# A change to a kernel

A Trainium2 kernel in Tile. Each change is traced through the code before it is run; then its result is given, and at the end why.

## The inputs

From the reference program:

~~~python
kernel_name = 'mk_conv_seq_d2_conv_nchw64_a5f704'
~~~

The reference program's inputs, by name, type and shape:

~~~text
x: float32 [8, 64, 64, 64]
L0_conv_wq: float32 [64, 64]
L0_conv_bq: float32 [64]
L0_conv_wk: float32 [64, 64]
L0_conv_bk: float32 [64]
L0_conv_wv: float32 [64, 64]
L0_conv_bv: float32 [64]
L1_conv_move1: float32 [1, 64, 1, 1]
L1_conv_w1: float32 [64, 64, 1, 1]
L1_conv_cb1: float32 [64]
L1_conv_gamma1: float32 [64]
L1_conv_beta1: float32 [64]
L1_conv_rm1: float32 [64]
L1_conv_rv1: float32 [64]
L1_conv_move3: float32 [1, 64, 1, 1]
L1_conv_w3: float32 [64, 64, 3, 3]
L1_conv_cb3: float32 [64]
L1_conv_gamma3: float32 [64]
L1_conv_beta3: float32 [64]
L1_conv_rm3: float32 [64]
L1_conv_rv3: float32 [64]
L1_conv_move5: float32 [1, 64, 1, 1]
L1_conv_w5: float32 [64, 64, 5, 5]
L1_conv_cb5: float32 [64]
L1_conv_gamma5: float32 [64]
L1_conv_beta5: float32 [64]
L1_conv_rm5: float32 [64]
L1_conv_rv5: float32 [64]
L1_conv_gw: float32 [64, 16]
L1_conv_gb: float32 [64]
~~~

## The kernel

This version passes the check below. Parts that the changes do not touch are left out, as marked.

~~~python
from contextlib import ExitStack
import concourse.bass as bass
import concourse.tile as tile
from concourse import mybir
from concourse._compat import with_exitstack
from concourse.masks import make_identity
F32 = mybir.dt.float32
BF16 = mybir.dt.bfloat16
I32 = mybir.dt.int32
AF = mybir.ActivationFunctionType
ALU = mybir.AluOpType
AX = mybir.AxisListType
PSUM = bass.MemoryType.PSUM
P = 128
C = 64
HH = 64
N = HH * HH
KS = (1, 3, 5)
QB = 512
NQ = N // QB
NK = N // P
ROWS = QB // HH
SPLIT = [slice(0, 224), slice(224, QB)]
H = C
# ... lines 25 to 31 left out
def conv_seq_kernel(ctx, tc, x, wqv, wk, wv, w1, w3, w5, wtap, gw, out):
# ... lines 33 to 35 left out
    of = out.rearrange("b c h w -> (b c) (h w)")
    img = [slice(0, C), slice(C, P)]
    cp = ctx.enter_context(tc.tile_pool(name="const", bufs=1))
# ... lines 39 to 41 left out
    fp = ctx.enter_context(tc.tile_pool(name="fp", bufs=1))
    sm = ctx.enter_context(tc.tile_pool(name="small", bufs=2))
    dp = ctx.enter_context(tc.tile_pool(name="dram", bufs=2, space=bass.MemoryType.DRAM))
    ps_s = ctx.enter_context(tc.tile_pool(name="ps_s", bufs=2, space=PSUM))
    ps_a = ctx.enter_context(tc.tile_pool(name="ps_a", bufs=1, space=PSUM))
    ps_m = ctx.enter_context(tc.tile_pool(name="ps_m", bufs=2, space=PSUM))
    def m_tile(name):
        return ps_m.tile([P, QB], F32, tag="m", name=name)
    def x_tile(name):
        return xp.tile([P, N], F32, tag="x", name=f"x_{name}")
    def load_x(name, rows, queues=(nc.sync,)):
        xt = x_tile(name)
        for c in range(4):
            cols = bass.ts(c, N // 4)
# ... lines 56 to 82 left out
    ones = cp.tile([P, P], F32, tag="ones", name="ones")
    nc.vector.memset(ones, 1.0)
    ident = cp.tile([P, P], F32, tag="ident", name="ident")
    make_identity(nc, ident)
# ... lines 87 to 112 left out
    bv2 = cp.tile([P, 1], F32, tag="bv2", name="bv2")
    ngb = cp.tile([P, 1], F32, tag="ngb", name="ngb")
    inv = cp.tile([P, 3], F32, tag="inv", name="inv")
    def warm(n):
        t = m_tile("warm")
        for _ in range(n):
            nc.tensor.matmul(t[:, 0:P], ones, ones, start=True, stop=True)
    def projection():
        t = m_tile("mm_p")
        nc.tensor.matmul(t[:, 0:P], wq_s, wk_s, start=True, stop=True)
        nc.vector.tensor_copy(mm, t[:, 0:P])
    def key_bias():
        t = m_tile("kb_p")
        nc.tensor.matmul(t[:, 0:1], wk_s, bq_s, start=True, stop=True)
        nc.vector.tensor_copy(kb, t[:, 0:1])
    def vectors():
        nc.vector.tensor_scalar(inv, rv, BN_EPS, None, ALU.add)
        nc.vector.tensor_scalar(bv2, bv_s, 2.0, None, ALU.mult)
        nc.vector.tensor_scalar(ngb, gb_s, -1.0, None, ALU.mult)
        nc.scalar.activation(inv, inv, AF.Sqrt)
        nc.scalar.activation(lim[:, 2:3], ones[:, 0:1], AF.Exp)
    sf = cp.tile([P, 3], F32, tag="sf", name="sf")
    nm = cp.tile([P, 3], F32, tag="nm", name="nm")
    def weight_mean(n):
        one = slice(n, n + 1)
        nc.vector.tensor_reduce(nm[:, one], w_all[:, taps[n]], AX.X, ALU.add, negate=True)
        nc.vector.tensor_scalar(nm[:, one], nm[:, one], 1.0 / (C * KS[n] ** 2), None, ALU.mult)
    def weight_scale(n):
        one = slice(n, n + 1)
        nc.vector.tensor_reduce(
            sf[:, one], w_all[:, taps[n]], AX.X, ALU.add, apply_absolute_value=True
        )
        nc.vector.tensor_scalar(sf[:, one], sf[:, one], 1.0 / (C * KS[n] ** 2), None, ALU.mult)
# ... lines 146 to 149 left out
    def norms():
        nc.vector.reciprocal(inv, inv)
        nc.vector.tensor_tensor(inv, inv, gamma, ALU.mult)
        nc.vector.tensor_tensor(scale, inv, sf, ALU.mult)
        for i, (n, f) in enumerate(((1, 1 / 24), (2, 1 / 360), (2, 1 / 45))):
            nc.vector.tensor_scalar(frac[:, i : i + 1], scale[:, n : n + 1], f, None, ALU.mult)
        nc.vector.tensor_tensor(sh3, cb, rm, ALU.subtract)
        nc.vector.tensor_tensor(sh3, sh3, inv, ALU.mult)
        nc.vector.tensor_tensor(sh3, sh3, beta, ALU.add)
        nc.vector.tensor_reduce(shift, sh3, AX.X, ALU.add)
    diag = cp.tile([C, 3, C], F32, tag="diag", name="diag")
    nmb = cp.tile([P, 3, C], F32, tag="nmb", name="nmb")
    def mean_rows():
        for n in range(3):
            nc.vector.tensor_scalar(diag[:, n, :], ident[0:C, 0:C], nm[0:C, n : n + 1], None, ALU.mult)
    def mean_rows_out():
        pm = m_tile("nmb_p")
        nc.tensor.matmul(
            pm[:, 0 : 3 * C], ones[0:C, :], diag.rearrange("p n c -> p (n c)"), start=True, stop=True
        )
        nc.vector.tensor_copy(nmb, pm[:, 0 : 3 * C].rearrange("p (n c) -> p n c", c=C))
    def centre(n):
        ws = w_tap[:, FIRST[n] : FIRST[n + 1], :]
        nc.vector.tensor_tensor(
            ws, ws, nmb[:, n : n + 1, :].broadcast_to([P, len(TAPS[n]), C]), ALU.add
        )
    def weight_signs(n):
        nc.scalar.activation(
            wt[:, FIRST[n] : FIRST[n + 1], :], w_tap[:, FIRST[n] : FIRST[n + 1], :], AF.Sign
        )
    def tap_row(k, r):
        at = FIRST[k // 2] + k * r
        return wt[:, at : at + k, :].rearrange("p k c -> p (k c)")
    def weight_combinations(k):
        tt, ts, stt = nc.vector.tensor_tensor, nc.vector.tensor_scalar, nc.vector.scalar_tensor_tensor
        w, g = wc[k], [tap_row(k, r) for r in range(k)]
        e, o = (w[:, k + 1 + i, :] for i in range(2))
        def ones_():
            tt(e, g[0], g[2], ALU.add)
            if k == 5:
                tt(e, e, g[4], ALU.add)
                tt(o, g[1], g[3], ALU.add)
            tt(w[:, 0, :], e, o if k == 5 else g[1], ALU.add)
            tt(w[:, 1, :], e, o if k == 5 else g[1], ALU.subtract)
            if k == 5:
                ts(w[:, 0:2, :], w[:, 0:2, :], 5.0, None, ALU.mult)
        def twos(i, g):
            stt(e, g[k - 1], 4.0, g[k - 3], ALU.mult, ALU.add)
            if k == 5:
                stt(e, e, 4.0, g[0], ALU.mult, ALU.add)
                stt(o, g[3], 4.0, g[1], ALU.mult, ALU.add)
            for f in (2.0, -2.0):
                stt(w[:, i, :], o if k == 5 else g[1], f, e, ALU.mult, ALU.add)
                i += 1
        def ends():
            ts(e, g[0], 15.0 if k == 5 else 1.0, None, ALU.mult)
            ts(o, g[k - 1], -15.0 if k == 5 else 4.0, None, ALU.mult)
        steps = [ones_, lambda: twos(2, g)]
        if k == 5:
            steps.append(lambda: twos(4, g[::-1]))
        return steps + [ends]
    class Pair:
        def __init__(self, name, xt):
            self.name, self.x = name, xt
            self.xs = sm.tile([P, 8], F32, tag="xs", name=f"xs_{name}")
            self.q, self.x2, self.s, self.y1, self.acc, self.o = {}, {}, {}, {}, {}, {}
            self.sides = []
            self.es, self.r, self.joint, self.sc, self.gap, self.t = {}, {}, None, None, None, None
        def tile(self, pool, tag, i, shape=(P, QB), dtype=F32):
            return pool.tile(list(shape), dtype, tag=tag, name=f"{tag}_{self.name}_{i}")
        def mean_part(self, c, cols, scalar=False):
            if scalar:
                junk = sm.tile([P, N // 4], BF16, tag="cl", name=f"mean_{self.name}_{c}")
                nc.scalar.activation(
                    junk[:, 0 : cols.stop - cols.start],
                    self.x[:, cols],
                    AF.Identity,
                    accum_out=self.xs[:, c : c + 1],
                )
            else:
                nc.vector.tensor_reduce(self.xs[:, c : c + 1], self.x[:, cols], AX.X, ALU.add)
        def mean_sum(self, parts=4):
            self.xm = self.tile(sm, "xm", 0, (P, 1))
            nc.vector.tensor_reduce(self.xm, self.xs[:, 0:parts], AX.X, ALU.add)
        def mean_scores(self):
            self.pm = m_tile(f"pm_{self.name}")
            for b in range(2):
                nc.tensor.matmul(
                    self.pm[img[b], 0:1], mm[img[b], img[b]], self.xm[img[b]], start=True, stop=True
                )
# ... lines 240 to 245 stand in the diff
            self.v = self.tile(xp, "v", 0, (P, NK, P))
            wx = self.wx = self.tile(sm, "wx", 0, (P, C + 2))
            for b in range(2):
                nc.vector.tensor_copy(wx[img[b], 0:C], wv_s[img[b], img[b]])
# ... lines 250 to 255 stand in the diff
            nc.vector.tensor_copy(q[img[0]], self.pq[0][img[0]])
            nc.scalar.copy(q[img[1]], self.pq[1][img[1]])
        def early_values(self):
            pv = self.pv = acc_banks(f"pv_{self.name}_e")
            for i in range(4):
                for h in range(2):
                    for b in range(2):
                        nc.tensor.matmul(
                            pv[b][img[h], i * C : (i + 1) * C],
                            self.x[img[b], bass.ds(i * P + h * H, H)],
                            self.wx[img[b], 0:C],
                            start=True,
                            stop=True,
                        )
        def early_values_out(self):
            for b in range(2):
# ... lines 272 to 294 stand in the diff
            for b in range(2):
                nc.scalar.activation(
                    e[:, b, :], ps[:, b, :], AF.Exp, scale=1.0 / 8.0, bias=self.add[:, b, j, 1:2]
                )
            return e
        def early_unary(self):
            self.eu = self.tile(sm, "eu", 0, (P, 2, NK))
            nc.scalar.activation(self.eu[:, :, 0:4], self.add[:, :, :, 0], AF.Exp)
        def mean_to_queries(self, qb):
            q = self.q[qb]
            nc.vector.tensor_scalar(q, q, self.mx, None, ALU.subtract)
        def values(self, g, unary=True):
            pv = ps_s.tile([P, 2, QB], F32, tag="s", name=f"pv_{self.name}_{g}")
            w = C + 1
            for i in range(4):
                for h in range(2):
                    for b in range(2):
                        nc.tensor.matmul(
                            pv[img[h], b, i * w : (i + 1) * w],
                            self.x[img[b], bass.ds((4 * g + i) * P + h * H, H)],
                            self.wx[img[b], 0:w],
                            start=True,
                            stop=True,
                        )
            pvv = pv[:, :, 0 : 4 * w].rearrange("p b (t c) -> p b t c", c=w)
            nc.scalar.copy(
                self.v[:, 4 * g : 4 * g + 4, :].rearrange("p t (b c) -> p b t c", b=2),
                pvv[:, :, :, 0:C],
            )
            if unary:
                if g == 0:
                    self.eu = self.tile(sm, "eu", 0, (P, 2, NK))
                nc.scalar.activation(
                    self.eu[:, :, 4 * g : 4 * g + 4], pvv[:, :, :, C], AF.Exp
                )
        def unary_part(self, g):
            t = self.tile(sm, "cl", g)
            tv = t.rearrange("p (t b c) -> p b t c", b=2, c=C)
            nc.vector.tensor_tensor(
                tv,
                self.v[:, 4 * g : 4 * g + 4, :].rearrange("p t (b c) -> p b t c", b=2),
                self.eu[:, :, 4 * g : 4 * g + 4].unsqueeze(3).broadcast_to([P, 2, 4, C]),
                ALU.mult,
            )
            if g == 0:
                self.vu = t
            else:
                if g == 1:
                    old, self.vu = self.vu, self.tile(fp, "vu", 0)
                else:
                    old = self.vu
                nc.vector.tensor_tensor(self.vu, old, t, ALU.add)
        def unary_sum(self):
            for w in (2 * P, P):
# ... lines 349 to 369 stand in the diff
            for b in range(2):
                nc.vector.tensor_scalar(wu[img[b], img[b]], ones[img[b], 0:C], u[img[b]], None, ALU.mult)
            us = self.tile(sm, "us", 0, (P, NQ))
            ux = self.tile(sm, "ux", 0, (P, NQ))
            um = self.tile(sm, "um", 0, (P, NQ))
            def logits(nb, again):
                pu = m_tile(f"pu_{self.name}_{nb}_{again}")
                nc.tensor.matmul(pu, wu, self.x[:, bass.ts(nb, QB)], start=True, stop=True)
                return pu
            for nb in range(NQ):
                nc.vector.tensor_reduce(um[:, nb : nb + 1], logits(nb, 0), AX.X, ALU.max)
            top = self.tile(sm, "top", 0, (P, 1))
            nc.vector.tensor_reduce(top, um, AX.X, ALU.max, negate=True)
            for nb in range(NQ):
                one = slice(nb, nb + 1)
                eu = self.tile(sm, "cl", f"e{nb}")
                nc.scalar.activation(eu, logits(nb, 1), AF.Exp, bias=top, accum_out=us[:, one])
                nc.vector.scalar_tensor_tensor(
                    eu, eu, 1.0, self.x[:, bass.ts(nb, QB)], ALU.mult, ALU.mult, accum_out=ux[:, one]
                )
            su = self.tile(sm, "su", 1, (P, 1))
            xu = self.tile(sm, "xu", 0, (P, 1))
            nc.vector.tensor_reduce(su, us, AX.X, ALU.add)
            nc.vector.tensor_reduce(xu, ux, AX.X, ALU.add)
            nc.vector.reciprocal(su, su)
            nc.vector.tensor_tensor(xu, xu, su, ALU.mult)
            po = m_tile(f"pw_{self.name}")
            nc.tensor.matmul(po[:, 0:1], wv_s, xu, start=True, stop=True)
            self.ou = self.tile(sm, "ou", 0, (P, 1))
            nc.vector.tensor_tensor(self.ou, po[:, 0:1], bv2, ALU.add)
        def check(self, r, i, sides=(0, 1)):
            w = r.shape[-1]
            for side in sides:
                if w <= 8:
                    junk = self.tile(sm, "ck", f"{i}_{side}", (P, 8), BF16)
                else:
                    junk = self.tile(fp, "rc", f"ck_{i}_{side}", dtype=BF16)
                nc.scalar.activation(
                    junk[:, 0:w],
                    r,
                    AF.Sign,
                    bias=lim[:, side : side + 1],
                    scale=1.0 - 2.0 * side,
                    accum_out=fit[:, side, i : i + 1],
                )
        def query_tiles(self, qb, two=None):
            self.pq = (two or misc_banks)(f"pq_{self.name}_{qb}")
        def queries(self, qb, b):
            nc.tensor.matmul(
                self.pq[b][img[b], :],
                mm[img[b], img[b]],
                self.x[img[b], bass.ts(qb, QB)],
                start=True,
                stop=True,
            )
        def queries_out(self, qb):
            q = self.q[qb] = self.tile(sm, "q", qb)
            nc.vector.tensor_scalar(q[img[0]], self.pq[0][img[0]], self.mx[img[0]], None, ALU.subtract)
            nc.scalar.activation(q[img[1]], self.pq[1][img[1]], AF.Identity, bias=self.nmx[img[1]])
        def copy_x(self, qb, row):
            self.xc = self.tile(fp, "xc", qb, (P, SPLIT[1].stop - SPLIT[1].start))
            for b in range(2):
                c = SPLIT[1 - b]
                nc.sync.dma_start(
                    out=self.xc[img[1 - b], 0 : c.stop - c.start],
                    in_=xf[row + b * C : row + b * C + C, qb * QB + c.start : qb * QB + c.stop],
                )
        def split_queries(self, qb, b, h):
            c = SPLIT[h]
            w = c.stop - c.start
            data = self.x[img[b], bass.ts(qb, QB)][:, c] if h == b else self.xc[img[h], 0:w]
            nc.tensor.matmul(
                self.pq[h][img[b], 0:w], mm[img[h], img[h]], data, start=True, stop=True
            )
        def split_queries_out(self, qb):
            q = self.q[qb] = self.tile(sm, "q", qb)
            data = [self.pq[h][:, 0 : c.stop - c.start] for h, c in enumerate(SPLIT)]
            nc.vector.tensor_scalar(q[:, SPLIT[0]], data[0], self.mx, None, ALU.subtract)
            nc.scalar.activation(q[:, SPLIT[1]], data[1], AF.Identity, bias=self.nmx)
        def scores(self, qb, j, neg=None, part=(slice(0, QB), 1), exp=True):
# ... lines 450 to 453 left out
            for i in range(n):
                for h in range(2):
                    for b in range(2):
                        nc.tensor.matmul(
                            ps[img[h], b, i * w : (i + 1) * w],
                            self.x[img[b], bass.ds((n * j + i) * P + h * H, H)],
# ... lines 460 to 465 left out
            if neg is not None:
                for b in range(2):
                    nc.tensor.matmul(ps[:, b, :], ones[img[b], :], neg[img[b], :], start=False, stop=True)
# ... lines 469 to 487 left out
        def summed(self, qb, j, e, dram=False):
# ... lines 489 to 492 left out
            elif j == 1:
                self.es[qb] = self.tile(sm, "es", qb, (P, 2, QB))[:, :, 0 : e.shape[-1]]
# ... lines 495 to 503 left out
        def add_in_dram(self, qb, e, first=False):
# ... lines 505 to 529 left out
        def fold_last(self, qb):
            t = self.parts[:, 0, :]
            nc.vector.tensor_reduce(
                rec, t.rearrange("p (k i) -> p k i", i=32), AX.X, ALU.add
            )
            nc.vector.reciprocal(rec, rec)
# ... lines 536 to 545 left out
        def sums_wide(self, qb, part=(slice(0, QB), 1)):
            cols, n = part
            w = cols.stop - cols.start
            sums = m_tile(f"su_{self.name}_{qb}_{cols.start}")
            es = self.es.pop(qb)
            for i in range(n):
                for b in range(2):
                    nc.tensor.matmul(
                        sums[img[b], 0:w],
                        ones[:, 0:C],
# ... lines 556 to 560 left out
        def reciprocals_wide(self, qb, cols):
            if cols.start == 0:
                self.r[qb] = self.tile(fp, "r", qb)
            for a in range(cols.start, cols.stop, P):
                c = slice(a, min(a + P, cols.stop))
                sums, at = self.sums_p
                nc.vector.reciprocal(self.r[qb][:, c], sums[:, c.start - at : c.stop - at])
# ... lines 568 to 572 left out
        def finish(self, qb, cols=slice(0, QB)):
            x2 = self.x2[qb][:, cols]
            nc.vector.tensor_tensor(x2, x2, self.r[qb][:, cols], ALU.mult)
            nc.vector.scalar_tensor_tensor(
                x2, x2, self.ou, self.x[:, bass.ts(qb, QB)][:, cols], ALU.add, ALU.add
# ... lines 578 to 580 left out
        def join_blocks(self):
            y = [self.tile(sm, "cl", f"j{p}", (P, 2 * QB), BF16) for p in (P, C)]
            self.joint = y, self.tile(sm, "es", "j", (P, 2 * QB))
            for i in range(2):
                cols = bass.ts(i, QB)
                self.y1[NQ - 2 + i] = [t[:, cols] for t in y]
                self.s[NQ - 2 + i] = self.joint[1][:, cols]
        def signs(self, qb, r0=0, r1=ROWS, copy=nc.sync.dma_start):
            if qb not in self.y1:
                self.y1[qb] = [
                    sm.tile([p, QB], BF16, tag=f"y{p}", bufs=4, name=f"y{p}_{self.name}_{qb}")
# ... lines 592 to 620 left out
        def combine(self, k, y, d, f, t):
# ... lines 622 to 631 left out
            def plus_minus(i, a, by, b):
                for r in range(2):
# ... lines 634 to 636 left out
                    else:
                        stt(out, a, by, b, ALU.mult, op)
            if k == 5:
                d, d4 = d
                def differences():
                    tt(d, y[:, 0:10, :], y[:, 2:12, :], ALU.subtract)
                    nc.vector.tensor_scalar(d4, d, 4.0, None, ALU.mult)
# ... lines 644 to 647 left out
                def second():
                    stt(f[:, 2], pairs(y, 3), -9.0, f[:, 2], ALU.mult, ALU.add)
                    tt(f[:, 3], pairs(d4, 0), pairs(d4, 4), ALU.add)
                def third():
                    stt(ends(f), pairs(d, 2), -17.0, f[:, 3], ALU.mult, ALU.add)
                    plus_minus(0, one(2, 1), None, one(2, 0))
                def fourth():
                    for r in range(2):
                        stt(
                            t[:, 4 + 2 * r : 6 + 2 * r, :], one(0, 0), 2.0 - 4.0 * r, one(0, 1), ALU.mult, ALU.add
# ... lines 658 to 660 left out
            def differences():
                tt(d[:, 0:8, :], y[:, 0:8, :], y[:, 2:10, :], ALU.subtract)
                stt(f[:, 0], pairs(y, 1), -4.0, pairs(y, 3), ALU.mult, ALU.add)
                plus_minus(0, one(0, 1), None, one(0, 0))
            def last():
                a = pairs(d, 1)
                for r in range(2):
                    stt(
                        t[:, 4 + 2 * r : 6 + 2 * r, :], a[:, :, 0:w], 4.0 * r - 2.0, a[:, :, w:], ALU.mult, ALU.subtract
                    )
                stt(ends(f), pairs(d, 0), 4.0, pairs(d, 2), ALU.mult, ALU.subtract)
# ... lines 672 to 720 left out
        def gap_column(self):
            if self.gap is None:
                self.gap, self.n_gaps = self.tile(sm, "gap", 0, (P, 2 * NQ)), 0
# ... lines 724 to 728 left out
        def hold(self, z, i, n, by, vector=False):
# ... lines 730 to 734 left out
            if vector:
                nc.vector.tensor_scalar(out, z, frac[:, by : by + 1], None, ALU.mult)
            else:
                nc.scalar.activation(out, z, AF.Identity, scale=frac[:, by : by + 1])
        def join(self, z, i, n):
            out = self.t[:, i : i + n, :].rearrange("p n w -> p (n w)")
            nc.vector.scalar_tensor_tensor(out, z, frac[:, 1:2], out, ALU.mult, ALU.add)
# ... lines 742 to 751 left out
        def end_products(self, qb):
            sv = self.s[qb].rearrange("p (q r) -> p q r", q=2)
            for n, at in ((6, 0), (7, 3 * HH)):
                out = sv[:, :, at : at + HH]
                nc.vector.scalar_tensor_tensor(
                    out, self.t[:, n, :].rearrange("p (q w) -> p q w", w=HH), 6.0, out, ALU.mult, ALU.add
                )
            self.t = None
        def add_pair(self, qb, n):
            sv = self.s[qb].rearrange("p (q i r) -> p q i r", q=2, i=2)
            x = self.pairs[:, n].rearrange("p q i w -> p q (i w)")
            for i, by in enumerate(((-4.0, -4.0), (1.0, 4.0), (1.0, 0.25))[n]):
                gap = dict(accum_out=self.gap_column()) if n == 2 else {}
                out = sv[:, :, i, :]
                nc.vector.scalar_tensor_tensor(out, x, by, out, ALU.mult, ALU.add, **gap)
        def rows(self, qb):
            return qb * ROWS, ROWS, self.y1[qb]
        def joint_rows(self, r0, r1):
            y = [t[:, r0 * HH : r1 * HH] for t in self.joint[0]]
            return N // HH - 2 * ROWS + r0, r1 - r0, y
        def conv_tap(self, rows, z, b, h, n, i, first, last):
# ... lines 773 to 775 left out
            else:
                r, c = TAPS[n][i]
                src = sy[n][0] if h == b else (self.sc3, self.sc)[n - 1]
                data = src[img[h], bass.ds(r0 + r, nr), c : c + HH]
# ... lines 780 to 786 left out
        def convs_out(self, rows, z, n, late=False):
# ... lines 788 to 800 left out
            for h in range(len(z[n])):
                gap = dict(accum_out=self.gap_column()) if n == 2 and (late or h == 1) else {}
                if late and (n, h) == (2, 0):
                    side = self.tile(fp, ("vu", "xc")[len(self.sides)], "late", (P, w))
# ... lines 805 to 808 left out
                else:
                    nc.vector.scalar_tensor_tensor(
                        s, z[n][h][:, 0:w], scale[:, n : n + 1], s, ALU.mult, ALU.add, **gap
# ... lines 812 to 815 left out
        def gate_mean(self):
            self.ga = self.tile(sm, "ga", 0, (P, 1))
            self.n_mean = self.n_gaps
            nc.vector.tensor_reduce(self.ga, self.gap[:, 0 : self.n_gaps], AX.X, ALU.add)
        def gate_logits(self):
            self.pg = m_tile(f"pg_{self.name}")
# ... lines 822 to 834 left out
        def gate_out(self):
            self.gt = self.tile(sm, "gt", 0, (P, 1))
            nc.scalar.activation(self.gt, self.pg[:, 0:1], AF.Exp, bias=ngb, scale=-1.0 / N)
            nc.vector.tensor_scalar(self.gt, self.gt, 1.0, None, ALU.add)
            nc.vector.reciprocal(self.gt, self.gt)
        def store(self, qb, rows, parts=1):
            s, x2, w = self.s.pop(qb), self.x2.pop(qb), QB // parts
            for i in range(parts):
                c = bass.ts(i, w)
                nc.vector.scalar_tensor_tensor(s[:, c], s[:, c], self.gt, x2[:, c], ALU.mult, ALU.add)
# ... lines 845 to 871 left out
        for at in range(max(len(seq) for seq in seqs.values())):
# ... lines 873 to 893 left out
    def mix_rows(q, c):
# ... lines 895 to 917 left out
        for _, h, b, (n, i, _) in order:
            if n == ("q",):
                q[0].split_queries(q[1], b, h)
            elif n == (1,):
                if left[n] == 2:
                    p.z1 = m_tile(f"z{p.name}_{qb}_1")
                p.conv_tap((r0, ROWS, y), [[p.z1]], b, 0, 0, 0, True, True)
            else:
                if banks5 is None:
                    banks5 = score_banks(f"z{p.name}_{qb}_5")
                if n[0] == 3:
                    if acc is None:
                        acc = acc_banks(f"z{p.name}_{qb}_3")
                    z = acc[n[1] // 4][:, bass.ts(n[1] % 4, 2 * HH)]
                elif n[1] in (4, 5):
                    z = banks5[0][:, bass.ts(n[1] - 4, 2 * HH)]
                elif n[1] < 4:
                    z = banks5[1][:, bass.ts(n[1], 2 * HH)]
                else:
                    if ends is None:
                        ends = m_tile(f"z{p.name}_{qb}_5e")
                    z = ends[:, bass.ts(n[1] - 6, 2 * HH)]
                p.row_product(z, b, *n, i)
            left[n] -= 1
            if left[n] > 0:
                continue
            if n == ("q",):
                q[0].split_queries_out(q[1])
            elif n == (3, 5):
                p.hold(acc[1][:, 0 : 4 * HH], 6, 2, 0, True)
            elif n == (5, 3):
                p.hold(banks5[0][:, 0 : 4 * HH], 4, 2, 2)
            elif n == (3, 3):
                p.hold(acc[0], 0, 4, 0)
        if c is not None:
            p.join(ends[:, 0 : 4 * HH], 6, 2)
            p.join(banks5[1], 0, 4)
    def one_bank(name):
        return [m_tile(name)]
    def banks(pool, tag):
        def two(name):
            t = pool.tile([P, 2, QB], F32, tag=tag, name=name)
            return [t[:, 0, :], t[:, 1, :]]
        return two
    quarters = [slice(c * N // 4, (c + 1) * N // 4) for c in range(4)]
    score_banks = banks(ps_s, "s")
    def score_tiles(name):
        return [ps_s.tile([P, 2, QB], F32, tag="s", name=f"{name}_{h}")[:, 0, :] for h in range(2)]
    def acc_banks(name):
        return [ps_a.tile([P, QB], F32, tag=f"acc{h}", name=f"{name}_{h}") for h in range(2)]
    def misc_banks(name):
        return [m_tile(f"{name}_{h}") for h in range(2)]
    def rows_of(pr):
        return slice(pr * P, (pr + 1) * P)
    def attend(pairs, early):
        pending = None
        n_blocks = n_pairs * NQ
        def block(g):
            return pairs[g // NQ], g % NQ
        def rows(g):
            return pairs[g // NQ], pairs[g // NQ].rows(g % NQ)
        def plan(g):
            at = {}
            def put(i, f, *a):
                at.setdefault(i, []).append((f, a))
            pr, qb = divmod(g, NQ)
            def nx():
                return pairs[pr + 1]
            if g >= 1:
                p, b = block(g - 1)
                put(0, p.weighted_out, b)
                put(0, p.send, b)
                put(0, p.gather, b)
            def both():
                q = block(g + 1) if g + 1 < n_blocks else None
                mix_rows(q, rows(g - 3) if g >= 3 else None)
            if g >= 1:
                put(0, both)
# ... lines 996 to 1001 stand in the diff
                put(1 if pr else 3, pairs[g // NQ].unary_out)
            if g == 1:
                put(5, mean_rows_out)
            if g >= 3:
                p3, b3 = block(g - 3)
                put(1, p3.begin_rows, b3)
                put(2, p3.sums_of_pairs)
                put(3, p3.odd_powers)
                put(3, p3.end_products, b3)
                put(4, p3.add_pair, b3, 0)
                put(8, p3.add_pair, b3, 1)
                put(9, p3.add_pair, b3, 2)
            if g >= 1:
                put(5, p.fold_first, b)
                put(6, p.fold, b)
                put(7, p.fold_last, b)
                put(8, p.spread, b)
                put(9, p.check_block, b, 0)
                put(11, p.check_block, b, 1)
                at0 = 13 if g < n_blocks - 1 else 11
                put(at0, p.added, b)
                put(at0 + 2, p.finish, b)
                put(at0 + (3 if g < n_blocks - 1 else 4), p.signs_wide, b, 2)
                put(at0 + (5 if g < n_blocks - 1 else 6), p.signs_wide, b, 1)
                put(at0 + 7, p.signs, b)
            if g + 2 < n_blocks:
                put(2, lambda: block(g + 2)[0].copy_x(block(g + 2)[1], (g + 2) // NQ * P))
            if 2 <= g < n_blocks - 1:
                p2, b2 = block(g - 2)
                for i in range(5):
                    put(18 + i, p2.row_step, b2, 5, i)
                put(22, p2.row_copies, 5)
                for i in range(2):
                    put(23 + i, p2.row_step, b2, 3, i)
                put(24, p2.row_copies, 3)
            if g == n_blocks - 4:
                put(14, p.copy_tile)
            if qb == 2 and pr >= 1:
                put(11, pairs[pr - 1].gate_mean)
                put(13, pairs[pr - 1].gate)
            if qb in (2, 3) and pr >= 1:
                for i in range(NQ // 2):
                    put((15, 12)[qb - 2] + 4 * i, pairs[pr - 1].store, NQ // 2 * (qb - 2) + i, rows_of(pr - 1))
            if g == 0:
                for i in range(NQ):
                    if i > 0:
                        put(4 * i - 1, pairs[0].values, i)
                    put(4 * i + 1, pairs[0].unary_part, i)
                put(31, pairs[0].unary_sum)
                for i, n in enumerate((2, 1, 0)):
                    put(8 + 8 * i, weight_mean, n)
                    put(12 + 8 * i, weight_scale, n)
                put(28, mean_rows)
            if g == 1:
                for i, n in enumerate((2, 1, 0)):
                    put(7 + 3 * i, centre, n)
                    put(8 + 3 * i, weight_signs, n)
                for i, f in enumerate(weight_combinations(5) + weight_combinations(3)):
                    put(17 + 2 * i, f)
            if g == 2:
                put(10, norms)
            if pr + 1 < n_pairs:
                if qb == 2:
                    def begin():
                        pairs[pr + 1] = Pair(str(pr + 1), x_tile(str(pr + 1)))
                    def load(cols):
                        nc.sync.dma_start(out=nx().x[:, cols], in_=xf[rows_of(pr + 1), cols])
                    put(1, begin)
                    for c in range(8):
                        put(9 + 2 * c, load, bass.ts(c, N // 8))
                if qb == 3:
                    for c in range(8):
                        cols = slice(c * QB, (c + 1) * QB)
                        put(14 + 2 * c, lambda c=c, cols=cols: nx().mean_part(c, cols, True))
                    put(30, lambda: nx().mean_sum(8))
                if qb >= 4:
                    for h in range(2):
                        i = 2 * (qb - 4) + h
                        put(14 + 8 * h, lambda i=i: nx().values(i))
                        put(17 + 8 * h, lambda i=i: nx().unary_part(i))
                    if qb == NQ - 1:
                        put(28, lambda: nx().unary_sum())
            if g == n_blocks - 1:
                put(1, pairs[-1].join_blocks)
            return at
        def plan_last():
            at, (first, _) = {}, PARTS
            for i, steps in plan(n_blocks - 1).items():
                at[i * QB // first[0].stop] = steps
            def put(i, f, *a):
                at.setdefault(i, []).append((f, a))
            p, b = pairs[-1], NQ - 1
            cols = first[0]
            r1 = cols.stop // HH
            put(NK - 5, lambda: mix(None, rows(n_blocks - 3), one_bank, score_banks))
            put(NK - 2, lambda: mix(None, (p, p.joint_rows(0, 6)), one_bank, score_banks))
            put(NK, p.weighted_out, b, cols)
            put(NK + 1, p.added, b, cols)
            put(NK + 1, p.sums_wide, b, first)
            put(NK + 1, p.reciprocals_wide, b, cols)
            put(NK + 2, p.finish, b, cols)
            put(NK + 3, lambda: p.check(p.r[b][:, cols], n_blocks - 1))
            put(NK + 4, p.signs_wide, b, 2, 0, r1)
            put(NK + 5, p.signs_wide, b, 1, 0, r1)
            put(NK + 6, p.signs, b, 0, r1)
            return at
        for g in range(n_blocks):
            pr, qb = divmod(g, NQ)
            last = g == n_blocks - 1
            at = plan_last() if last else plan(g)
            p = pairs[pr]
            parts = PARTS if last else ((slice(0, QB), 1),)
            steps = [(part, j) for part in parts for j in range(NK // part[1])]
            for i, (part, j) in enumerate(steps):
                first = g == 0 and j < len(early)
                e = early[j] if first else p.scores(qb, j, None, part)
                new = (p, (qb, j, e), part)
                if pending is not None:
                    pending[0].weighted(*pending[1], pending[2])
                    pending[0].summed(*pending[1], g < n_blocks - 1)
                for f, a in at.pop(i, ()):
                    f(*a)
                pending = new
            assert not at, at.keys()
        pending[0].weighted(*pending[1], pending[2])
        pending[0].summed(*pending[1])
        p, b = pairs[-1], NQ - 1
        part = PARTS[1]
        cols = part[0]
        r0, r1 = cols.start // HH, ROWS
        p.weighted_out(b, cols)
        p.sums_wide(b, part)
        p.added(b, cols)
        p.reciprocals_wide(b, cols)
        p.check(p.r[b][:, cols], n_pairs * (NQ + 1), (0,))
        p.finish(b, cols)
        for n in (2, 1):
            p.signs_wide(b, n, r0, r1, None)
            p.copy_signs(b, n, r0, r1, (nc.vector.tensor_copy, nc.gpsimd.tensor_copy))
        p.signs(b, r0, r1, nc.gpsimd.tensor_copy)
        def acc_bank(h):
            return lambda name: [ps_a.tile([P, QB], F32, tag=f"acc{h}", name=name)]
        def count(side):
            p.check(p.r[b][:, cols], n_pairs * (NQ + 1), (side,))
        mix(None, (p, p.joint_rows(6, 12)), acc_bank(0), score_banks, True)
        p.gate_mean()
        mix(None, (p, p.joint_rows(12, 16)), acc_bank(1), score_banks, True, [(count, 1)])
        p.gate_logits()
# ... lines 1150 to 1155 stand in the diff
        p.gate_out()
        p.sides_in()
# ... lines 1158 to 1165 stand in the diff
            nc.scalar.dma_start(out=of[rows_p, bass.ts(i, QB)], in_=p.s[i])
        p.store(2, rows_p, parts=2)
        good = sm.tile([P, 1], I32, tag="good", name="good")
        nc.vector.tensor_copy(good, pb[:, 0:1])
        for i in range(3, NQ):
            p.store(i, rows_p)
        return good
    with tc.manual_schedule():
        first = Pair("0", xt)
        warm(6)
        projection()
        vectors()
        key_bias()
        warm(6)
        first.mean_part(0, quarters[0])
        first.query_tiles(0, score_tiles)
        for b in range(2):
            first.queries(0, b)
        first.early_queries(0)
        early = [first.scores(0, j, exp=False) for j in range(2)]
        first.mean_part(1, quarters[1], True)
        first.mean_part(2, quarters[2])
        for c in range(2):
            first.mean_part(3 + c, slice(N * (6 + c) // 8, N * (7 + c) // 8), c == 1)
        first.value_tiles()
        first.early_values()
        load_weights()
        first.mean_sum(5)
        first.mean_scores()
        first.mean_scores_out()
# ... lines 1196 to 1205 stand in the diff
    with tc.If(n_good < P):
        neg = fp.tile([P, QB], F32, tag="t5", name="neg")
        nc.vector.memset(neg, 0.0)
        with tc.For_i(0, n_pairs * P, P) as row:
            rows = bass.ds(row, P)
            p = Pair("g", load_x("g", rows))
            for c in range(4):
                p.mean_part(c, quarters[c])
# ... lines 1214 to 1219 stand in the diff
                p.values(g, unary=False)
            for qb in range(NQ):
                mix((p, qb), None)
                for h in range(QB // P):
                    part = sm.tile([P, 2, NQ], F32, tag="part", name=f"part_{qb}_{h}")
                    for kb_ in range(NQ):
                        ps = ps_s.tile([P, 2, QB], F32, tag="s", name=f"px_{qb}_{h}_{kb_}")
                        for b in range(2):
                            nc.tensor.matmul(
                                ps[:, b, :],
                                p.q[qb][img[b], bass.ts(h, P)],
                                p.x[img[b], bass.ts(kb_, QB)],
                                start=True,
                                stop=True,
                            )
                        nc.vector.tensor_reduce(part[:, :, kb_], ps, AX.X, ALU.max)
                    nm = sm.tile([P, 2], F32, tag="nmx", name=f"nmx_{qb}_{h}")
                    nc.vector.tensor_reduce(nm, part, AX.X, ALU.max, negate=True)
                    pn = m_tile(f"pn_{qb}_{h}")
                    for b in range(2):
                        nc.tensor.matmul(
                            pn[C * b : C * b + 1, 0:P], nm[:, b : b + 1], ident, start=True, stop=True
                        )
                        nc.vector.tensor_copy(
                            neg[C * b : C * b + 1, bass.ts(h, P)], pn[C * b : C * b + 1, 0:P]
                        )
                for j in range(NK):
                    e = p.scores(qb, j, neg)
                    p.weighted(qb, j, e)
                    p.summed(qb, j, e)
                p.weighted_out(qb)
                p.sums_wide(qb)
                p.reciprocals_wide(qb, slice(0, QB))
                p.added(qb)
                p.finish(qb)
            p.copy_tile()
            for qb in range(NQ):
                for n in (1, 2):
                    p.signs_wide(qb, n)
            for qb in range(NQ):
                p.signs(qb)
                mix(None, (p, p.rows(qb)), acc_banks, score_banks)
            p.gate_mean()
            p.gate()
            for qb in range(NQ):
                p.store(qb, rows)
def kernel(**inputs):
    import numpy as np
    import concourse.bacc as bacc
    from concourse.bass_utils import run_bass_kernel_spmd
    def twice(w):
        a, b = w.shape
        z = np.zeros((2 * a, 2 * b), w.dtype)
        z[:a, :b] = w
        z[a:, b:] = w
        return z
    def conv(name):
        return np.asarray(inputs["L1_conv_" + name])
    lin = {n: np.asarray(inputs["L0_conv_" + n]) for n in ("wq", "wk", "wv", "bq", "bv")}
    groups = 4
    cg = C // groups
    order = np.arange(C).reshape(cg, groups).T.reshape(C)
    gw, gb = conv("gw"), conv("gb")
    gate_w = np.zeros((C, C), gw.dtype)
    for new, old in enumerate(order):
        g = old // cg
        gate_w[g * cg : (g + 1) * cg, new] = gw[old]
    cols = [conv(f"{n}{k}").reshape(C) for n in ("move", "cb", "gamma", "beta", "rm", "rv") for k in KS]
    cols += [lin["bq"], lin["bv"], gb[order]]
    vecs = np.stack(cols, axis=1)
    wtap = np.concatenate(
        [conv(f"w{k}").transpose(1, 2, 3, 0).reshape(C, k * k, C) for k in KS], axis=1
    )
    arrays = {
        "x": np.asarray(inputs["x"]),
# ... lines 1295 to 1314 left out
~~~

## The check

Each version is built for the chip and then run in the instruction-level simulator with its race detector on. The run must end, and the outputs must be finite and agree with the reference within bounds. A version can fail by a data race, a semaphore race, a deadlock, NaN or inf, wrong values, a read of memory that it has not written, or a refusal by the build. The simulator fills memory that was never written with NaN and refuses most reads of bytes that still belong to an earlier tile. Tile gives a tile its slot at its first write; tiles of one tag take their slots in the order in which the code first writes them, while other ready work may be reordered; a deadlock over slots is found when the kernel is built. The race detector takes semaphore waits and drains, with what follows from them, as order. Queue order serves between TensorE's matmuls and transposes, except in the row-tile case below; on another engine it does not order a compute instruction's write after an earlier compute instruction's read, whatever the distance. It also counts as data races, when nothing orders them, two engines on one PSUM bank and 32-partition quadrant, reads included; two matmuls from different row tiles of one tiling mode into one bank and quadrant; and two Pool instructions in which different Q7 cores both read or both write the same 16 partitions, the cores being counted from each operand's start partition. A wait on an engine's compute instruction covers its earlier compute instructions. Most reads of SBUF or PSUM bytes last written under another tensor's name are refused, padding included.

## Change 1, to the kernel above

~~~diff
--- before.py
+++ after.py
@@ -240,6 +240,7 @@
         def mean_scores_out(self):
             self.mx = self.tile(sm, "mx", 0, (P, 1))
             nc.vector.tensor_scalar(self.mx, self.pm[:, 0:1], 1.0 / N, None, ALU.mult)
+        def minus_mean_scores(self):
             self.nmx = self.tile(sm, "nmx", 0, (P, 1))
             nc.vector.tensor_scalar(self.nmx, self.pm[:, 0:1], -1.0 / N, None, ALU.mult)
         def value_tiles(self):
@@ -250,6 +251,10 @@
         def value_weights(self, tiles=True):
             if tiles:
                 self.value_tiles()
+            else:
+                nc.vector.tensor_scalar(
+                    self.wx[:, C + 1 : C + 2], self.pm[:, 0:1], -1.0 / (8 * N), None, ALU.mult
+                )
             nc.vector.tensor_tensor(self.wx[:, C : C + 1], self.mx, kb, ALU.add)
         def early_queries(self, qb):
             q = self.q[qb] = self.tile(sm, "q", qb)
@@ -272,23 +277,23 @@
                 nc.scalar.copy(
                     self.v[:, 0:4, img[b]], self.pv[b][:, 0 : 4 * C].rearrange("p (t c) -> p t c", c=C)
                 )
-        def early_columns(self):
-            nc.vector.tensor_scalar(self.wx[:, C + 1 : C + 2], self.nmx, 1.0 / 8.0, None, ALU.mult)
-            pb = misc_banks(f"pb_{self.name}_e")
-            for i in range(4):
+        def early_columns(self, i0):
+            if i0 == 0:
+                self.add = self.tile(sm, "add", 0, (P, 2, 4, 2))
+            pb = misc_banks(f"pb_{self.name}_e{i0}")
+            for i in range(2):
                 for h in range(2):
                     for b in range(2):
                         nc.tensor.matmul(
                             pb[b][img[h], 2 * i : 2 * i + 2],
-                            self.x[img[b], bass.ds(i * P + h * H, H)],
+                            self.x[img[b], bass.ds((i0 + i) * P + h * H, H)],
                             self.wx[img[b], C : C + 2],
                             start=True,
                             stop=True,
                         )
-            self.add = self.tile(sm, "add", 0, (P, 2, 4, 2))
             for b in range(2):
                 nc.vector.tensor_copy(
-                    self.add[:, b], pb[b][:, 0:8].rearrange("p (t c) -> p t c", c=2)
+                    self.add[:, b, i0 : i0 + 2], pb[b][:, 0:4].rearrange("p (t c) -> p t c", c=2)
                 )
         def early_exponentials(self, ps, j):
             e = ep.tile([P, 2, QB], F32, tag="e", name=f"e_{self.name}_e{j}")
@@ -349,21 +354,21 @@
                 nc.vector.tensor_tensor(
                     self.vu[:, 0:w], self.vu[:, 0:w], self.vu[:, w : 2 * w], ALU.add
                 )
-            su = self.tile(sm, "su2", 0, (P, 2))
-            nc.vector.tensor_reduce(su, self.eu, AX.X, ALU.add)
-            self.eub = self.tile(sm, "cl", "s")[:, 0:P]
+            nc.vector.tensor_reduce(self.vu[:, P : P + 2], self.eu, AX.X, ALU.add)
+        def unary_end(self):
+            self.po = m_tile(f"po_{self.name}")
+            nc.tensor.matmul(self.po[:, 0 : P + 2], ones, self.vu[:, 0 : P + 2], start=True, stop=True)
+        def unary_out(self):
+            po = self.po
+            su, raw = (self.tile(sm, n, 0, (P, 1)) for n in ("su", "raw"))
             for b in range(2):
-                nc.vector.tensor_scalar(self.eub[:, img[b]], ones[:, 0:C], su[:, b : b + 1], None, ALU.mult)
-        def unary_end(self):
-            po = self.po = m_tile(f"po_{self.name}")
-            nc.tensor.matmul(po[:, 0:1], self.vu[:, 0:P], ones[:, 0:1], start=True, stop=True)
-            nc.tensor.matmul(po[:, 1:2], self.eub, ones[:, 0:1], start=True, stop=True)
-        def unary_out(self):
-            su = self.tile(sm, "su", 0, (P, 1))
-            nc.vector.reciprocal(su, self.po[:, 1:2])
+                nc.vector.reciprocal(su[img[b]], po[img[b], P + b : P + b + 1])
             self.check(su, n_pairs * NQ + int(self.name))
+            nc.vector.scalar_tensor_tensor(
+                self.tile(sm, "cl", "o")[:, 0:P], po[:, 0:P], 1.0, ident, ALU.mult, ALU.mult, accum_out=raw
+            )
             self.ou = self.tile(sm, "ou", 0, (P, 1))
-            nc.vector.scalar_tensor_tensor(self.ou, self.po[:, 0:1], su, bv2, ALU.mult, ALU.add)
+            nc.vector.scalar_tensor_tensor(self.ou, raw, su, bv2, ALU.mult, ALU.add)
         def shifted_unary(self):
             u = self.tile(sm, "u", 0, (P, 1))
             nc.vector.tensor_tensor(u, self.mx, kb, ALU.add)
@@ -996,6 +1001,7 @@
             if qb == 4 and pr + 1 < n_pairs:
                 put(1, lambda: nx().mean_scores())
                 put(1, lambda: nx().mean_scores_out())
+                put(1, lambda: nx().minus_mean_scores())
                 put(2, lambda: nx().value_weights())
             if qb == 0 and pr >= 1 or g == 1:
                 put(1 if pr else 3, pairs[g // NQ].unary_end)
@@ -1150,6 +1156,8 @@
         nb_ = sm.tile([P, 1], F32, tag="nb", name="nb")
         nc.vector.tensor_reduce(nb_, fit, AX.XY, ALU.add)
         nc.vector.tensor_scalar(nb_, nb_, n_pairs * (16.0 * NQ + 2.0) - 16.0 + 2 * QB, None, ALU.is_equal)
+        pb = m_tile("pb")
+        nc.tensor.matmul(pb[:, 0:1], ones, nb_, start=True, stop=True)
         pre = acc_banks("pre")
         for i in range(2):
             nc.tensor.matmul(pre[i], ident, p.x2[i], start=True, stop=False)
@@ -1158,8 +1166,6 @@
         diag_g = sm.tile([P, P], F32, tag="diag_g", bufs=1, name="diag_g")
         nc.scalar.activation(diag_g, ident, AF.Identity, scale=p.gt)
         rows_p = rows_of(n_pairs - 1)
-        pb = m_tile("pb")
-        nc.tensor.matmul(pb[:, 0:1], ones, nb_, start=True, stop=True)
         for i in range(2):
             nc.tensor.matmul(pre[i], diag_g, p.s[i], start=False, stop=True)
             nc.scalar.copy(p.s[i], pre[i])
@@ -1196,10 +1202,12 @@
         warm(3)
         first.early_values_out()
         first.value_weights(False)
-        first.early_columns()
+        first.early_columns(0)
         early = [first.early_exponentials(ps, j) for j, ps in enumerate(early)]
+        first.minus_mean_scores()
+        first.mean_to_queries(0)
+        first.early_columns(2)
         first.early_unary()
-        first.mean_to_queries(0)
         mix((first, 1), None)
         good = attend([first] + [None] * (n_pairs - 1), early)
     n_good = nc.values_load(good[0:1, 0:1])
@@ -1214,6 +1222,7 @@
             p.mean_sum()
             p.mean_scores()
             p.mean_scores_out()
+            p.minus_mean_scores()
             p.value_weights()
             p.shifted_unary()
             for g in range(NQ):
~~~

### Trace

1. The hunks, in order.
- a. `nmx` moves into a new `minus_mean_scores`, so its read of the PSUM tile `pm` (tag "m", `ps_m`, bufs=2) can be placed later.
- b. `value_weights(False)` now writes `wx[:, C+1:C+2]` from `pm`, times `-1/(8*N)`.
- c. `early_columns(i0)` runs in two halves; each call takes `misc_banks`, two "m" tiles, and fills `add[:, b, i0:i0+2]`.
- d. `unary_sum`, `unary_end`, `unary_out`: sums go to `vu[:, 128:130]`; one matmul of 130 columns into `po`; the diagonal is taken with `ident` and `accum_out=raw`; new tag "raw", new "cl" tile "o".
- e. `plan` adds `minus_mean_scores` at step 1 for qb == 4.
- f, g. `pb = m_tile("pb")` and its matmul move ahead of `pre` and `gate_out`.
- h. Prologue inside `tc.manual_schedule()`: `early_columns(0)`, `early_exponentials`, `minus_mean_scores`, `mean_to_queries(0)`, `early_columns(2)`, `early_unary`.
- i. The fallback branch calls `minus_mean_scores` after `mean_scores_out`.

2. Hunks a, c, h: the "m" slots in the prologue. `ps_m` has `bufs=2`, and `m_tile` always uses `tag="m"`, so two "m" tiles can be live. First writes and last reads in code order:
- `first.mean_scores()` writes `pm_0`: one slot, call it A.
- `mean_scores_out` reads `pm_0` for `mx`.
- `warm(3)` writes the tile "warm": slot B. It has no reader and is released after its three matmuls.
- `value_weights(False)` reads `pm_0` for `wx[:, 65:66]`.
- `early_columns(0)`: `pb = misc_banks(...)`, that is `[m_tile(f"{name}_{h}") for h in range(2)]`. Trip i=0, h=0, b=0 writes `pb[0][0:64, 0:2]`: slot B. Trip i=0, h=0, b=1 writes `pb[1][0:64, 0:2]` and needs a second slot.
- `first.minus_mean_scores()` reads `self.pm[:, 0:1]`, after all of that.

Before the change the last read of `pm_0` was in `mean_scores_out`, so A and B were both free at `early_columns`. Now `pm_0` is still live: three tiles, `pm_0`, `pb_0_e0_0` and `pb_0_e0_1`, meet two slots. Which release can give `pb[1]` a slot?

3. Slot B, held by `pb[0]`. Its release follows its last reader, `tensor_copy(self.add[:, 0, 0:2], pb[0][:, 0:4]...)`. That copy reads columns 0 to 3 on all 128 partitions, so it needs the four b=0 matmuls: (i,h) = (0,0), (0,1), (1,0), (1,1). The loop has b innermost, so in code order three of them stand behind the first write of `pb[1]` on TensorE. The Trainium skill, "PSUM — Partial Sum Buffer", states that matmuls start and complete in program order. Issued as written, the second matmul holds the other three, and B is not released.

4. Slot A, held by `pm_0`. Its release follows `tensor_scalar(self.nmx, self.pm[:, 0:1], -1.0 / N, ...)` on VectorE. In code order VectorE has, ahead of it, the two copies into `self.add`; the copy for b=1 reads `pb[1]`, and the copy for b=0 waits as in step 3. The same page states that the VectorE queue is strict FIFO. Issued as written the chain closes: first matmul into `pb[1]` needs slot A; A needs the `nmx` instruction; that stands behind the copy out of `pb[0]`; that copy needs matmuls standing behind the first matmul into `pb[1]`.

5. Can reordering break the chain? By data alone the `nmx` instruction depends only on `pm_0` and a free "nmx" slot, so a scheduler free to move ready work could issue it ahead of the `add` copies, and A would be released. The whole prologue stands in `with tc.manual_schedule():`. The printed lines do not say what that context does. The printed code inside it places every instruction by hand (`put(i, f, ...)` by step number, `warm(6)` between stages), which suggests that each engine keeps the written order. On that reading neither release of steps 3 and 4 can happen. This is the one point that the printed lines indicate without defining it.

6. Shapes of hunk c. For i0=0 the keys are tiles 0 and 1, columns 0:2 and 2:4 of each bank; for i0=2 tiles 2 and 3, x columns 256 to 511. `pb[b][:, 0:4]` rearranges to (128, 2, 2), as does `add[:, b, i0:i0+2]`. Row tile b writes only `pb[b]`. `early_exponentials` reads `add[:, b, j, 1:2]` for j = 0, 1, written by the first call; `early_unary` reads `add[:, :, :, 0]` after the second. `early_columns(2)` comes after `minus_mean_scores` and would find both slots. Every read has its writer.

7. Hunk b. Old value: `nmx / 8` = `-pm / (8N)`; new value is the same product. `wx` has C+2 = 66 columns, so column 65 is in range. One PSUM input on VectorE is legal.

8. Hunk d. After the folds `vu[:, 0:128]` holds per-key-partition sums, laid out (b, c); columns 128 to 255 are dead after the w=128 fold, which reads them on VectorE before the reduce overwrites 128:130, a dependency Tile tracks. `eu` is (128, 2, 32); reduced over X it gives two columns. `matmul(po[:, 0:130], ones, vu[:, 0:130])` puts each column's sum over partitions in every row: 130 fp32 columns, inside one bank. The product with `ident`, summed along the row, gives `raw[p]` = column sum p, the old `po[:, 0:1]`. `po[img[b], 128+b]` is the total of `eu` for image b, the old `po[:, 1:2]`; both halves of `su` are written before `check`. `raw` and `su` are fp32 pointer or tensor operands in SBUF from partition 0. The "cl" tile "o" is written once and never read, while "cl" "s" is gone, so pressure on that tag does not grow. Values agree.

9. Hunks e and i. `mean_scores`, `mean_scores_out`, `minus_mean_scores` follow each other with no other "m" tile between, and `value_weights()` with tiles=True does not read `pm`. `nmx` is written before `split_queries_out` of the next pair uses it. In the prologue `mix((first, 1), None)` also follows `minus_mean_scores`. Closed.

10. Hunks f and g. `pb` is now first written while `pg`, from `gate_logits`, is live until `gate_out`: two tiles, two slots. `pre` uses "acc0" and "acc1". `pb` is read by `tensor_copy(good, pb[:, 0:1])` as before, and no "m" tile is printed in between. Whether the `mix` before it leaves an "m" tile live is in lines left out. The printed lines give no third tile.

11. Weighing. Values, shapes and operands hold in hunks b, c, d, e, f, g and i. The fault is in the prologue: `pm_0` keeps one of two "m" slots until `minus_mean_scores`, while `early_columns(0)` interleaves writes into two further "m" tiles whose copies precede that read on VectorE. With the written order kept, the cycle of step 4 holds on every run and is met at the build, before any simulation. A pass would need the scheduler to reorder inside the manual schedule, for example to hoist the `nmx` instruction. The forecast is a deadlock over PSUM slots, found when the kernel is built.

Verdict before the run: it deadlocks (chance of passing: 17 in 100).

### Result

The version deadlocked.

~~~text
DeadlockException: Deadlock detected!
Tile pb_0_e0_1_239 (needed by I-241, InstMatmult from kernel.py::287) is waiting for a slot of tag 'm' of pool 'ps_m' (bufs=2); all of that tag's slots are held by pb_0_e0_0_238, pm_0_224.
If the tiles on a line above must be live at the same time, raise bufs= for their tag or give some of them another tag.
  line 1320, in kernel: with tile.TileContext(nc) as tc:
~~~

## Trying a fix

Steps 2 to 4 found this fault: `pb_0_e0_1_239`, needed by I-241, is the third "m" tile; `pb_0_e0_0_238` and `pm_0_224` hold both `bufs=2` slots. Taking `nmx` from `mx` frees `pm_0` before `early_columns(0)` and keeps the new order.

~~~diff
--- before.py
+++ after.py
@@ -243,5 +243,5 @@
         def minus_mean_scores(self):
             self.nmx = self.tile(sm, "nmx", 0, (P, 1))
-            nc.vector.tensor_scalar(self.nmx, self.pm[:, 0:1], -1.0 / N, None, ALU.mult)
+            nc.vector.tensor_scalar(self.nmx, self.mx, -1.0, None, ALU.mult)
         def value_tiles(self):
             self.v = self.tile(xp, "v", 0, (P, NK, P))
~~~

The last read of `pm_0` becomes the `wx` write in `value_weights(False)`, ahead of `early_columns(0)`, so both "m" slots can go to its banks. `early_columns(2)` then waits only for earlier copies. N is a power of two, so negating `mx` gives the old `nmx`; SBUF use does not grow. The remaining risk is a hidden second fault, chiefly around `pb` beside `pg` or the wider `po`. Chance of passing: 85 in 100.

The patched version passed the check.

The pass confirms that two "m" slots serve the prologue once `nmx` comes from `mx`; the patched version was not run on a chip. The patch cures the fault for the check: `pm_0` has no reader left after `value_weights(False)`, and `minus_mean_scores` keeps its later place. It gives up the separate read of `pm`, so `nmx` now depends on `mx`. No hunk was tested alone.

## Why change 1 failed

A tag has `bufs` slots, and a waiting tile gets one only when a holder is released, after the holder's last access; the message shows the rule at work. The kernel before the change also took two "m" tiles in `early_columns`, but it was protected: its last read of `pm` stood in `mean_scores_out`, ahead of that call.

On a chip. The build stops while the instructions are being ordered, so no program exists and nothing reaches a chip.

The trace in hindsight. The forecast was right. Step 2 decided it by counting three tiles against two slots; steps 3 and 4 closed the cycle. Step 5 rested on a reading of `tc.manual_schedule()`; the deadlock shows that the `nmx` instruction was not moved ahead here. Step 10 rested on left-out lines of `mix`; the patched version keeps `pb` where the change put it, so that doubt closes for the check. The pass also agrees with the values argued in steps 6 to 9, except that hunk i stands in the fallback branch, and nothing printed shows that the run took that branch. The trace named no second fault, and the run showed none.

To carry over. When a change moves the last read of a pool tile later, list the first writes of the same tag up to that read and count the live tiles against `bufs`. A count above `bufs` is a deadlock only if every holder's release waits, directly or through other waits, on the write that has no slot; otherwise that write only waits. Where the written order is kept, a helper that takes two tiles and interleaves its writes into them needs both slots at once.
